# A change to a kernel

A Trainium2 kernel in raw Bass. Each change is traced through the code before it is run; then its result is given, and at the end why.

## The inputs

From the reference program:

~~~python
kernel_name = 'mk_prb_d1_jaxref_r8_6e9a6e'
~~~

The reference program's inputs, by name, type and shape:

~~~text
L0_attn_x: float32 [16, 256, 256]
L0_attn_wq: float32 [256, 256]
L0_attn_wk: float32 [256, 256]
L0_attn_wv: float32 [256, 256]
L0_attn_wo: float32 [256, 256]
L0_attn_fq1_w: float32 [16, 16]
L0_attn_fq1_b: float32 [16]
L0_attn_fq2_w: float32 [16, 16]
L0_attn_fq2_b: float32 [16]
L0_attn_fk1_w: float32 [16, 16]
L0_attn_fk1_b: float32 [16]
L0_attn_fk2_w: float32 [16, 16]
L0_attn_fk2_b: float32 [16]
L0_attn_norm_w: float32 [16]
L0_ffn_router_w: float32 [8, 256]
L0_ffn_gate_w: float32 [8, 512, 256]
L0_ffn_up_w: float32 [8, 512, 256]
L0_ffn_down_w: float32 [8, 256, 512]
~~~

## The kernel

This version passes the check below. Parts that the changes do not touch are left out, as marked.

~~~python
from contextlib import ExitStack
import concourse.bass as bass
from concourse import mybir
from concourse.alu_op_type import AluOpType as ALU
F32 = mybir.dt.float32
F32R = mybir.dt.float32r
BF16 = mybir.dt.bfloat16
I32 = mybir.dt.int32
U32 = mybir.dt.uint32
ACT = mybir.ActivationFunctionType
X_AXIS = mybir.AxisListType.X
P = 128
NT = 4096
D = 256
KC = D // P
BLK = 512
NBLK = NT // BLK
TT = BLK // P
DK = 16
HH = P // DK
PAIRS = HH // 2
NE = 8
NI = 512
IC = NI // P
TOP_P = 0.9
LN_EPS = 1e-5
RMS_EPS = 1e-5
AUG = D + NE
FT = 256
SUB = FT // P
MAX_TILES = NT // FT
WE = KC * NI * 2 + IC * D
# ... lines 33 to 40 stand in the diff
    def link(self, ins):
        ins.then_inc(self.sem, 1)
        self.n += 1
        self.eng.wait_ge(self.sem, self.n if self.base is None else self.base + self.n)
def build(nc, x, wqk_nat, small, wvr, wo, wffn, out):
    ctx = ExitStack()
    with ctx:
# ... lines 48 to 57 left out
        ident = sb("ident", [P, P])
        head_mask = sb("head_mask", [P, HH, DK])
        head_mean = sb("head_mean", [P, P])
        causal = sb("causal", [P, P])
        before = sb("before", [P, P], BF16)
        ones_bf = sb("ones_bf", [P, P], BF16)
# ... lines 64 to 66 left out
        lower_e = sb("lower_e", [P, NE, NE])
        parity = sb("parity", [P, 2])
        parity_b = sb("parity_b", [P, 2])
        eps = sb("eps", [P, 1])
        bq2 = sb("bq2", [P, 1])
        smalls = sb("smalls", [P, 4 * DK + 5])
        wqk_hi = sb("wqk_hi", [P, 4, KC, D], F32R)
        wqk_lo = sb("wqk_lo", [P, 4, KC, D], F32R)
        wvr_hi = sb("wvr_hi", [P, KC, AUG], F32R)
        wvr_lo = sb("wvr_lo", [P, KC, AUG], F32R)
# ... lines 77 to 85 left out
        idx_acc = sb("idx_acc", [P, NE, 2, NT // P])
# ... lines 87 to 92 left out
        stats = sb1("stats", [P, TT, 6])
# ... lines 94 to 98 left out
        ln_o = sb1("ln_o", [P, 2, BLK])
        slot_i = sb1("slot_i", [P, TT, NE], I32)
        lo_i = sb1("lo_i", [P, TT, NE], I32)
        xna = sb1("xna", [P, TT, AUG])
        xT_hi = sb1("xT_hi", [P, KC, BLK], F32R)
        xT_lo = sb1("xT_lo", [P, KC, BLK], F32R)
        t2q = sb1("t2q", [P, 2, BLK])
        t2k = sb1("t2k", [P, 2, 2, BLK])
        q = sb1("q", [P, 2, BLK])
        kz = sb1("kz", [P, 2, 2, BLK])
        kf = sb1("kf", [P, 2, 2, P])
        k_tok = sb1("k_tok", [P, 2, 2, P])
        kv = sb1("kv", [P, 2, 2, P])
        vz = sb1("vz", [P, TT, 2 * PAIRS, 4, DK])
        s_sb = sb1("s_sb", [P, NS, 4, P])
        sq = sb1("sq", [P, 2, BLK])
        rstd_o = sb1("rstd_o", [P, 2, BLK])
        on = sb1("on", [P, 2, BLK])
# ... lines 117 to 121 left out
        mx = sb1("mx", [P, TT])
        ls = sb1("ls", [P, TT, NE])
        ex = sb1("ex", [P, TT, NE])
        sm = sb1("sm", [P, TT])
        pr = sb1("pr", [P, TT, NE])
        c_gt = sb1("c_gt", [P, TT, NE, NE])
        c_eq = sb1("c_eq", [P, TT, NE, NE])
        cum = sb1("cum", [P, TT, NE])
        keep = sb1("keep", [P, TT, NE])
        sel = sb1("sel", [P, TT, NE], BF16)
        slot = sb1("slot", [P, TT, NE])
        slot_lo = sb1("slot_lo", [P, TT, NE])
        slot_hi = sb1("slot_hi", [P, TT, NE])
        oh_lo = sb1("oh_lo", [P, TT * NE, P], BF16)
# ... lines 136 to 151 left out
        h_lo = sb2("h_lo", [P, IC, FT], F32R)
        ybuf = sb2("ybuf", [P, SUB, D])
        w_tok = sb2("w_tok", [P, (NE * MAX_TILES + 1) * SUB * NE])
# ... lines 155 to 166 stand in the diff
                 "wt_ok scattered pool_gate dve_gate pe_gate")
# ... lines 168 to 174 stand in the diff
         wt_ok, scattered, pool_gate, dve_gate, pe_gate) = [sems[n] for n in names.split()]
        nat = w_raw[:, 0:2 * KC * D].rearrange("p (m c k) -> p m c k", m=2, c=KC)
        wvr_raw = w_raw[:, 2 * KC * D:2 * KC * D + KC * AUG].rearrange("p (c k) -> p c k", c=KC)
        wo_raw = w_raw[:, 2 * KC * D + KC * AUG:3 * KC * D + KC * AUG].rearrange("p (c k) -> p c k", c=KC)
        down0 = 2 * KC * NI
# ... lines 180 to 183 left out
        def _(sp):
            sp.dma_start(xa[:, :, :], x_blk[0]).then_inc(x_in, DMA)
            sp.dma_start(smalls[:, :], small).then_inc(loads, DMA)
            sp.dma_start(nat, wqk_nat).then_inc(natural, DMA)
            sp.dma_start(wvr_raw, wvr).then_inc(loads, DMA)
            sp.dma_start(wo_raw, wo).then_inc(loads, DMA)
            sp.wait_ge(split_ok, 2)
            sp.dma_start(w_raw[:, :], wffn[0]).then_inc(w_in, DMA)
            def block_step(s, last):
# ... lines 193 to 203 stand in the diff
            block_step(NBLK - 1, True)
            for e in range(1, NE):
                sp.wait_ge(wsplit, PIECES * e)
                sp.dma_start(w_raw[:, :], wffn[e]).then_inc(w_in, DMA)
        @block.gpsimd
        def _(pool):
            g = nc.gpsimd
            g.memset(ident[:, :], 0.0).then_inc(pool_step, 1)
            g.memset(head_mask[:, :, :], 1.0).then_inc(pool_step, 1)
            g.memset(causal[:, :], 1.0).then_inc(pool_step, 1)
            g.memset(before[:, :], 1.0).then_inc(pool_step, 1)
            g.memset(lower_e[:, :, :], 1.0).then_inc(pool_step, 1)
# ... lines 216 to 218 left out
            g.affine_select(out=head_mask[:, :, :], in_=head_mask[:, :, :], compare_op=ALU.is_ge, fill=0.0,
                            base=0, pattern=[[-DK, HH], [0, DK]], channel_multiplier=1).then_inc(pool_step, 1)
# ... lines 221 to 227 left out
            g.affine_select(out=head_mask[:, :, :], in_=head_mask[:, :, :], compare_op=ALU.is_ge, fill=0.0,
                            base=DK - 1, pattern=[[DK, HH], [0, DK]], channel_multiplier=-1).then_inc(pool_step, 1)
# ... lines 230 to 242 left out
            g.memset(vz[:, :, :, :, :], 0.0)
            g.memset(yout[:, :, :], 0.0).then_inc(yout_free, DMA)
            g.tensor_scalar(head_mean[:, :], head_mask[:, :, :].rearrange("p h d -> p (h d)"), 1.0 / DK, None,
                            ALU.mult).then_inc(masks, 1)
            b_reg = pool.alloc_register("pool_base")
# ... lines 248 to 254 stand in the diff
            def block_step(s, last):
                chain = Chain(pool, pool_step, pool.snap(b_reg))
                pool.wait_ge(slot_ok, s + 1)
                pool.sem_inc(pool_gate, 1)
                g.tensor_scalar(oh_rhs[:, :, 0, :], oh_hi[:, :, :], part[:, 0:1], None, ALU.mult)
# ... lines 260 to 266 left out
                for half in range(2):
                    pool.wait_ge(onhi_ok, 2 * s + half + 1)
                    g.tensor_tensor(on_lo[:, half, :], on[:, half, :], on_hi[:, half, :].bitcast(F32),
                                    ALU.subtract).then_inc(onlo_ok, 1)
# ... lines 271 to 283 left out
            step = pool.alloc_register("pool_steps")
            pool.reg_mov(step, b_reg)
            def link(ins):
                ins.then_inc(pool_step, 1)
                pool.wait_ge(pool_step, pool.snap(step) + 1)
                pool.reg_add(step, step, 1)
                pool.sem_inc(pool_gate, 1)
# ... lines 291 to 364 left out
        def _(act):
            a = nc.scalar
            for f in range(4):
                act.wait_ge(fused_ps, f + 1)
                a.activation(wqk_hi[:, f, :, :].rearrange("p c n -> p (c n)"), A[f][:, :], ACT.Copy).then_inc(setup_act, 1)
            def token_rstd(s):
                act.wait_ge(var_ok, s + 1)
                a.activation(ln_x[:, :], var_eps[:, :], ACT.Ln).then_inc(ln_x_ok, 1)
                act.wait_ge(ln_x_ok, s + 1)
# ... lines 374 to 380 stand in the diff
                act.wait_ge(on_ok, 2 * s + half + 1)
                a.activation(on_hi[:, half, :], on[:, half, :], ACT.Copy).then_inc(onhi_ok, 1)
# ... lines 383 to 424 stand in the diff
            done = act.alloc_register("act_tiles")
            act.reg_mov(done, 0)
            def tokens_hi(n):
                act.wait_ge(xg_free, n + 2)
                a.activation(gT_hi[:, :, :].rearrange("p c t -> p (c t)"), A[0][:, :], ACT.Copy).then_inc(ghi_ok, 1)
            tokens_hi(0)
            with act.Fori(0, NE // 2) as ep:
                for par in range(2):
                    n = act.value_load(n_tiles[0:1, bass.ds(ep * 2 + par, 1)], min_val=1, max_val=MAX_TILES)
                    with act.Fori(0, n):
                        t = act.snap(done, min_val=0, max_val=NE * MAX_TILES - 1)
                        for ic in range(IC):
# ... lines 437 to 439 left out
                            a.activation(h_hi[:, ic, :], h[:, ic, :], ACT.Copy).then_inc(hhi_ok, 1)
# ... lines 441 to 443 left out
                        a.activation(ybuf[:, 0, :], O[0][:, 0:D], ACT.Copy,
                                     scale=w_tok[:, bass.ds(t * (SUB * NE) + (ep * 2 + par), 1)]).then_inc(ya_ok, 1)
                        act.reg_add(done, done, 1)
        @block.vector
        def _(dve):
# ... lines 449 to 452 left out
            for f in range(4):
                v.tensor_tensor(feat[:, f, :].rearrange("p (h d) -> p h d", h=HH), head_mask[:, :, :],
                                smalls[:, f * DK:(f + 1) * DK].unsqueeze(1).to_broadcast([P, HH, DK]),
                                ALU.mult).then_inc(feat_ok, 1)
            for par in range(2):
                last = v.tensor_reduce(parity[:, par:par + 1], head_mask[:, par:HH:2, 0:1].rearrange("p h d -> p d h"),
                                       axis=X_AXIS, op=ALU.add)
# ... lines 460 to 468 left out
            v.tensor_tensor(wvr_lo[:, :, :], wvr_raw, wvr_hi[:, :, :].bitcast(F32), ALU.subtract)
            v.tensor_tensor(wo_lo[:, :, :], wo_raw, wo_hi[:, :, :].bitcast(F32), ALU.subtract).then_inc(split_ok, 1)
            for f in range(4):
                dve.wait_ge(setup_act, f + 1)
# ... lines 473 to 479 stand in the diff
                dve.wait_ge(x_in, DMA * s + DMA)
                for t in range(TT):
                    last = v.bn_stats(stats[:, t, :], xa[:, t, :])
                chain.link(last)
                dve.sem_inc(dve_gate, 1)
                for t in range(TT):
                    last = v.bn_aggr(mv[:, t, :], stats[:, t, :])
                chain.link(last)
                v.tensor_scalar(var_eps[:, :], mv[:, :, 1], LN_EPS, None, ALU.add).then_inc(var_ok, 1)
            def norm_refine(s, chain):
                dve.wait_ge(rs0_ok, s + 1)
# ... lines 491 to 494 left out
            def norm_apply(s, first=False):
                if not first:
                    dve.wait_ge(table_in, DMA * s)
                    dve.wait_ge(xt_ps, KC * s)
                for t in range(TT):
# ... lines 500 to 523 stand in the diff
                                causal[:, :].unsqueeze(1).to_broadcast([P, 4, P]), ALU.mult).then_inc(s_ok, 1)
            def softmax_head(s, chain):
                dve.wait_ge(lg_ok, s + 1)
                chain.link(v.tensor_reduce(mx[:, :], lg[:, :, :], axis=X_AXIS, op=ALU.max))
                v.tensor_tensor(ls[:, :, :], lg[:, :, :], mx[:, :].unsqueeze(2).to_broadcast([P, TT, NE]),
                                ALU.subtract).then_inc(ls_ok, 1)
            def softmax_tail(s, chain):
                dve.wait_ge(ex_ok, s + 1)
                chain.link(v.tensor_reduce(sm[:, :], ex[:, :, :], axis=X_AXIS, op=ALU.add))
# ... lines 533 to 558 stand in the diff
                                           from_end[:, :].unsqueeze(2).to_broadcast([P, TT, NE]), ALU.mult))
                dve.wait_ge(rank_ok, s + 1)
                chain.link(v.tensor_tensor(slot[:, :, :], slot[:, :, :], keep[:, :, :], ALU.add))
                chain.link(v.tensor_copy(slot_i[:, :, :], slot[:, :, :]))
                chain.link(v.tensor_scalar(lo_i[:, :, :], slot_i[:, :, :], P - 1, None, ALU.bitwise_and))
                chain.link(v.tensor_copy(slot_lo[:, :, :], lo_i[:, :, :]))
                chain.link(v.tensor_tensor(slot_hi[:, :, :], slot[:, :, :], slot_lo[:, :, :], ALU.subtract))
                n = TT * NE
                hi = slot_hi[:, :, :].rearrange("p t e -> p (t e)")
                v.tensor_tensor(oh_hi[:, :, :], hi_iota[:, :].unsqueeze(1).to_broadcast([P, n, NT // P]),
                                hi.unsqueeze(2).to_broadcast([P, n, NT // P]), ALU.is_equal).then_inc(slot_ok, 1)
                v.tensor_scalar(from_end[:, :], from_end[:, :], float(-BLK), None, ALU.add)
                chain.link(v.tensor_copy(base[:, 0, :], base[:, TT, :]))
            def one_hot(s, t):
                ins = v.tensor_tensor(oh_lo[:, t * NE:(t + 1) * NE, :], lo_iota[:, :].unsqueeze(1).to_broadcast([P, NE, P]),
                                      slot_lo[:, t, :].unsqueeze(2).to_broadcast([P, NE, P]), ALU.is_equal)
                if t == TT - 1:
                    ins.then_inc(lo_ok, 1)
            def head_norm(s, half, chain):
                dve.wait_ge(ro_ok, 2 * s + half + 1)
# ... lines 579 to 643 stand in the diff
                                              ALU.mult, ALU.add))
            v.tensor_copy(idx_all[:, :], idx_f[:, :, :].rearrange("p e n -> p (e n)"))
            chain.link(v.tensor_scalar(cum[0:1, 0, :], base[0:1, 0, :], float(FT - 1), None, ALU.add))
            chain.link(v.tensor_copy(cnt_i[:, :], cum[0:1, 0, :]))
# ... lines 648 to 656 left out
            def tokens_lo(n):
                dve.wait_ge(ghi_ok, n + 1)
                v.tensor_tensor(gT_lo[:, :, :].rearrange("p c t -> p (c t)"), A[0][:, :],
                                gT_hi[:, :, :].rearrange("p c t -> p (c t)").bitcast(F32), ALU.subtract).then_inc(glo_ok, 1)
                v.tensor_copy(w_tok[:, bass.ds(n * (SUB * NE), SUB * NE)].rearrange("p (a e) -> p a e", a=SUB),
                              xg[:, :, D:AUG]).then_inc(wt_ok, 1)
            tokens_lo(0)
            with dve.Fori(0, NE // 2) as ep:
                for par in range(2):
                    n = dve.value_load(n_tiles[0:1, bass.ds(ep * 2 + par, 1)], min_val=1, max_val=MAX_TILES)
                    with dve.Fori(0, n):
                        t = dve.snap(done, min_val=0, max_val=NE * MAX_TILES - 1)
                        for ic in range(IC):
# ... lines 670 to 672 left out
                            v.tensor_tensor(h_lo[:, ic, :], h[:, ic, :], h_hi[:, ic, :].bitcast(F32),
                                            ALU.subtract).then_inc(hlo_ok, 1)
# ... lines 675 to 677 left out
                        v.tensor_scalar(ybuf[:, 1, :], O[1][:, 0:D],
                                        w_tok[:, bass.ds(t * (SUB * NE) + (NE + par) + ep * 2, 1)], None,
                                        ALU.mult).then_inc(yd_ok, 1)
                        dve.reg_add(done, done, 1)
        @block.tensor
        def _(pe):
            mm = nc.tensor.matmul
            def product(out_ap, l_hi, l_lo, r_hi, r_lo, n, k):
                mm(out_ap, l_hi, r_hi, start=(k == 0), stop=False)
                mm(out_ap, l_hi, r_lo, start=False, stop=False)
                return mm(out_ap, l_lo, r_hi, start=False, stop=(k == n - 1))
# ... lines 689 to 696 left out
            pe.wait_ge(fused_ps, 4)
            pe.nop().then_inc(split_ok, 1)
            pe.wait_ge(fused_ok, 4)
# ... lines 700 to 767 stand in the diff
                pe.wait_ge(onlo_ok, 2 * s + 2)
                for t in range(TT):
                    tok = slice(t * P, (t + 1) * P)
                    for half in range(2):
                        o = product(O[t // 2][:, t % 2 * D:(t % 2 + 1) * D], on_hi[:, half, tok], on_lo[:, half, tok],
                                    wo_hi[:, half, :], wo_lo[:, half, :], 2, half)
# ... lines 774 to 826 stand in the diff
            block_step(NBLK - 1, True)
# ... lines 828 to 834 stand in the diff
                pe.wait_ge(gathered, n * (SUB * DMA) + SUB * DMA)
                for c in range(KC):
                    for sub in range(SUB):
                        last = nc.tensor.transpose(A[0][:, c * FT + sub * P:c * FT + (sub + 1) * P],
# ... lines 839 to 842 left out
            with pe.Fori(0, NE // 2) as ep:
                for par in range(2):
# ... lines 845 to 847 left out
                    with pe.Fori(0, n):
# ... lines 849 to 861 left out
                        for ic in range(IC):
                            pe.wait_ge(hlo_ok, t * IC + (ic + 1))
                            w = slice(down0 + ic * D, down0 + (ic + 1) * D)
                            for sub in range(SUB):
                                tok = slice(sub * P, (sub + 1) * P)
# ... lines 867 to 899 left out
~~~

## The check

Each version is built for the chip and then run in the instruction-level simulator with its race detector on. The run must end, and the outputs must be finite and agree with the reference within bounds. A version can fail by a data race, a semaphore race, a deadlock, NaN or inf, wrong values, a read of memory that it has not written, or a refusal by the build. The simulator fills memory that was never written with NaN and refuses most reads of bytes that still belong to an earlier tile. The race detector takes semaphore waits and drains, with what follows from them, as order. Queue order serves between TensorE's matmuls and transposes, except in the row-tile case below; on another engine it does not order a compute instruction's write after an earlier compute instruction's read, whatever the distance. It also counts as data races, when nothing orders them, two engines on one PSUM bank and 32-partition quadrant, reads included; two matmuls from different row tiles of one tiling mode into one bank and quadrant; and two Pool instructions in which different Q7 cores both read or both write the same 16 partitions, the cores being counted from each operand's start partition. A wait on an engine's compute instruction covers its earlier compute instructions. Most reads of SBUF or PSUM bytes last written under another tensor's name are refused, padding included.

## Change 1, to the kernel above

~~~diff
--- before.py
+++ after.py
@@ -33,8 +33,10 @@
 PIECES = 4
 PW = WE // PIECES
 NGROUP = 2 * 2 * PAIRS
-NS = 4
+NS = 3
 DMA = 16
+def group(i):
+    return i // (2 * PAIRS), i // PAIRS % 2, i % PAIRS
 class Chain:
     def __init__(self, eng, sem, base=None):
         self.eng, self.sem, self.base, self.n = eng, sem, base, 0
@@ -155,12 +157,19 @@
         A_all = ps("A_all", [P, 4, 512])
         A = [A_all[:, i, :] for i in range(4)]
         S = [ps(f"S{i}", [P, 512]) for i in range(2)]
-        scores_banks = S + A[0:2]
+        q_banks = [(A[0], S[1]), (A[1], S[0])]
+        k_banks = [(A[2], A[3]), (A[0], S[1])]
         values_banks = [A[2], A[3], A[0], A[1]]
+        idx_bank = S[0]
+        scores_banks = [S[1], S[0], A[0]]
+        kt_bank, kv_bank = A[2], A[3]
+        rank_bank = A[1]
+        ms_banks = [A[1], S[0]]
+        xt_banks = [A[2], A[3]]
         O = [ps(f"O{i}", [P, 512]) for i in range(2)]
         names = ("loads natural masks feat_ok fused_ps fused_ok split_ok setup_dve setup_act "
                  "x_in xn_ok xt_ps xhi_ok xlo_ok lg_ok proj_ps t2_ok qk_ok v_ps v_ok kf_ok kt_ps kt_ok kv_ps kv_ok "
-                 "s_ps s_ok pv_ps sq_ok ms_ps ro_ok var_ok rs0_ok ln_x_ok ln_o_ok on_ok onhi_ok onlo_ok wo_ps o_free xr_in yout_free y_ok "
+                 "s_ps s_ok pv_ps sq_ok ms_ps ro_ok var_ok rs0_ok ln_x_ok ln_o_ok on_ok onhi_ok onlo_ok wo_ps xr_in yout_free y_ok "
                  "ls_ok ex_ok sel_ok rank_ps rank_ok slot_ok lo_ok oh_ok idx_ps idx_ok w_ok table_in "
                  "dve_step pool_step act_step tab_ok w_in wsplit w_free "
                  "gi_step gathered xg_free ghi_ok glo_ok gu_ps silu_ok h_free hhi_ok hlo_ok y_ps ya_ok yd_ok "
@@ -168,7 +177,7 @@
         sems = {n: sem(n) for n in names.split()}
         (loads, natural, masks, feat_ok, fused_ps, fused_ok, split_ok, setup_dve, setup_act,
          x_in, xn_ok, xt_ps, xhi_ok, xlo_ok, lg_ok, proj_ps, t2_ok, qk_ok, v_ps, v_ok, kf_ok, kt_ps, kt_ok, kv_ps, kv_ok,
-         s_ps, s_ok, pv_ps, sq_ok, ms_ps, ro_ok, var_ok, rs0_ok, ln_x_ok, ln_o_ok, on_ok, onhi_ok, onlo_ok, wo_ps, o_free, xr_in, yout_free, y_ok,
+         s_ps, s_ok, pv_ps, sq_ok, ms_ps, ro_ok, var_ok, rs0_ok, ln_x_ok, ln_o_ok, on_ok, onhi_ok, onlo_ok, wo_ps, xr_in, yout_free, y_ok,
          ls_ok, ex_ok, sel_ok, rank_ps, rank_ok, slot_ok, lo_ok, oh_ok, idx_ps, idx_ok, w_ok, table_in,
          dve_step, pool_step, act_step, tab_ok, w_in, wsplit, w_free,
          gi_step, gathered, xg_free, ghi_ok, glo_ok, gu_ps, silu_ok, h_free, hhi_ok, hlo_ok, y_ps, ya_ok, yd_ok,
@@ -193,11 +202,11 @@
                 if not last:
                     sp.wait_ge(xn_ok, s + 1)
                     sp.dma_start(xa[:, :, :], x_blk[s + 1]).then_inc(x_in, DMA)
-                sp.wait_ge(o_free, 2 * s + 2)
+                sp.wait_ge(y_ok, 2 * s + 2)
                 sp.dma_start(xr[:, :, :], x_blk[s]).then_inc(xr_in, DMA)
                 sp.wait_ge(w_ok, s + 1)
                 sp.dma_start(table_blk[s], xna[:, :, :]).then_inc(table_in, DMA)
-                sp.wait_ge(y_ok, 2 * s + 2)
+                sp.wait_ge(y_ok, 2 * s + 4)
                 sp.dma_start(out_blk[s], yout[:, :, :]).then_inc(yout_free, DMA)
             with sp.Fori(0, NBLK - 1) as s:
                 block_step(s, False)
@@ -248,7 +257,7 @@
             pool.reg_mov(b_reg, 11)
             def first_keys(s):
                 for half in range(2):
-                    pool.wait_ge(qk_ok, 6 * s + 3 * half + 3)
+                    pool.wait_ge(qk_ok, 6 * s + (2, 6)[half])
                     first = [kz[:, half, par, :].rearrange("p (b c m) -> p b c m", b=2, c=2)[:, :, 0, :]
                              for par in range(2)]
                     g.tensor_tensor(kf[:, half, :, :], first[0], first[1], ALU.add).then_inc(kf_ok, 1)
@@ -374,7 +383,7 @@
                 a.activation(rstd_x[:, :], ln_x[:, :], ACT.Exp, scale=-0.5).then_inc(rs0_ok, 1)
             def head_rstd(s, half):
                 act.wait_ge(ms_ps, 2 * s + half + 1)
-                a.activation(ln_o[:, half, :], A[3 - half][:, :], ACT.Ln, bias=eps[:, 0:1]).then_inc(ln_o_ok, 1)
+                a.activation(ln_o[:, half, :], ms_banks[half][:, :], ACT.Ln, bias=eps[:, 0:1]).then_inc(ln_o_ok, 1)
                 act.wait_ge(ln_o_ok, 2 * s + half + 1)
                 a.activation(rstd_o[:, half, :], ln_o[:, half, :], ACT.Exp, scale=-0.5).then_inc(ro_ok, 1)
             def heads_hi(s, half):
@@ -383,42 +392,56 @@
             def front(s):
                 for c in range(KC):
                     act.wait_ge(xt_ps, KC * s + c + 1)
-                    a.activation(xT_hi[:, c, :], S[c][:, :], ACT.Copy).then_inc(xhi_ok, 1)
-            def second_maps(s):
-                for half in range(2):
-                    act.wait_ge(proj_ps, 4 * s + 2 * half + 1)
-                    a.activation(t2q[:, half, :], A[1][:, :], ACT.Identity, bias=bq2[:, 0:1],
-                                 scale=DK ** -0.5).then_inc(t2_ok, 1)
-                    act.wait_ge(proj_ps, 4 * s + 2 * half + 2)
-                    for par in range(2):
-                        a.activation(t2k[:, half, par, :], A[3][:, :], ACT.Identity, bias=parity_b[:, par:par + 1],
-                                     scale=parity[:, par:par + 1]).then_inc(t2_ok, 1)
+                    a.activation(xT_hi[:, c, :], xt_banks[c][:, :], ACT.Copy).then_inc(xhi_ok, 1)
+            def keys2(s, half):
+                act.wait_ge(proj_ps, 4 * s + (1, 4)[half])
+                for par in range(2):
+                    a.activation(t2k[:, half, par, :], k_banks[half][1][:, :], ACT.Identity, bias=parity_b[:, par:par + 1],
+                                 scale=parity[:, par:par + 1]).then_inc(t2_ok, 1)
+            def queries2(s, half):
+                act.wait_ge(proj_ps, 4 * s + half + 2)
+                a.activation(t2q[:, half, :], q_banks[half][1][:, :], ACT.Identity, bias=bq2[:, 0:1],
+                             scale=DK ** -0.5).then_inc(t2_ok, 1)
+            def values_out(s, t):
+                act.wait_ge(v_ps, TT * s + t + 1)
+                a.activation(vz[:, t, :, 0:4:3, :], values_banks[t][:, 0:D].rearrange("p (g e d) -> p g e d", e=2, d=DK),
+                             ACT.Copy).then_inc(v_ok, 1)
             def block_step(s, last):
-                for t in range(TT):
-                    act.wait_ge(v_ps, TT * s + t + 1)
-                    a.activation(vz[:, t, :, 0:4:3, :], values_banks[t][:, 0:D].rearrange("p (g e d) -> p g e d", e=2, d=DK),
-                                 ACT.Copy).then_inc(v_ok, 1)
-                act.wait_ge(kt_ps, s + 1)
-                a.activation(k_tok[:, :, :, :].rearrange("p a b m -> p (a b m)"), A[2][:, :], ACT.Copy).then_inc(kt_ok, 1)
+                values_out(s, 2)
+                values_out(s, 3)
                 act.wait_ge(ls_ok, s + 1)
                 a.activation(ex[:, :, :], ls[:, :, :], ACT.Exp).then_inc(ex_ok, 1)
+                act.wait_ge(kt_ps, s + 1)
+                a.activation(k_tok[:, :, :, :].rearrange("p a b m -> p (a b m)"), kt_bank[:, :], ACT.Copy).then_inc(kt_ok, 1)
                 if not last:
                     token_rstd(s + 1)
                 act.wait_ge(pv_ps, NGROUP * s + NGROUP // 2)
                 a.activation(sq[:, 0, :], O[0][:, :], ACT.Square).then_inc(sq_ok, 1)
                 head_rstd(s, 0)
+                if not last:
+                    front(s + 1)
                 heads_hi(s, 0)
-                if not last:
-                    front(s + 1)
                 act.wait_ge(pv_ps, NGROUP * s + NGROUP)
                 a.activation(sq[:, 1, :], O[1][:, :], ACT.Square).then_inc(sq_ok, 1)
+                if not last:
+                    keys2(s + 1, 0)
                 head_rstd(s, 1)
+                if not last:
+                    queries2(s + 1, 0)
                 heads_hi(s, 1)
                 if not last:
-                    second_maps(s + 1)
+                    queries2(s + 1, 1)
+                    keys2(s + 1, 1)
+                    values_out(s + 1, 0)
+                    values_out(s + 1, 1)
             token_rstd(0)
             front(0)
-            second_maps(0)
+            keys2(0, 0)
+            queries2(0, 0)
+            queries2(0, 1)
+            keys2(0, 1)
+            values_out(0, 0)
+            values_out(0, 1)
             with act.Fori(0, NBLK - 1) as s:
                 block_step(s, False)
             block_step(NBLK - 1, True)
@@ -473,7 +496,8 @@
                 last = v.tensor_tensor(wqk_lo[:, f, :, :].rearrange("p c n -> p (c n)"), A[f][:, :],
                                        wqk_hi[:, f, :, :].rearrange("p c n -> p (c n)").bitcast(F32), ALU.subtract)
                 last.then_inc(fused_ok, 1)
-            v.memset(mx[:, :], 0.0).then_inc(o_free, 2)
+            v.memset(mx[:, :], 0.0).then_inc(y_ok, 2)
+            v.memset(sm[:, :], 0.0).then_inc(idx_ok, 1)
             chain_reg = dve.alloc_register("dve_base")
             dve.reg_mov(chain_reg, 0)
             def norm_stats(s, chain):
@@ -500,24 +524,23 @@
                     last = v.tensor_scalar(xna[:, t, 0:D], xa[:, t, :], mv[:, t, 0:1], rstd_x[:, t:t + 1],
                                            ALU.subtract, ALU.mult)
                 last.then_inc(xn_ok, 1)
-            def front_tail(s):
-                for c in range(KC):
-                    dve.wait_ge(xhi_ok, KC * s + c + 1)
-                    v.tensor_tensor(xT_lo[:, c, :], S[c][:, :], xT_hi[:, c, :].bitcast(F32), ALU.subtract).then_inc(xlo_ok, 1)
+            def tokens_low(s, c):
+                dve.wait_ge(xhi_ok, KC * s + c + 1)
+                v.tensor_tensor(xT_lo[:, c, :], xt_banks[c][:, :], xT_hi[:, c, :].bitcast(F32), ALU.subtract).then_inc(xlo_ok, 1)
             def logits_out(s):
                 dve.wait_ge(v_ok, TT * s + 2)
                 v.tensor_copy(lg[:, 0:2, :], A_all[:, 2:4, D:AUG])
                 dve.wait_ge(v_ok, TT * s + 4)
                 v.tensor_copy(lg[:, 2:4, :], A_all[:, 0:2, D:AUG]).then_inc(lg_ok, 1)
-            def queries_keys(s):
-                for half in range(2):
-                    dve.wait_ge(t2_ok, 6 * s + 3 * half + 1)
-                    v.scalar_tensor_tensor(q[:, half, :], A[0][:, :], smalls[:, 4 * DK:4 * DK + 1], t2q[:, half, :],
-                                           ALU.add, ALU.mult).then_inc(qk_ok, 1)
-                    for par in range(2):
-                        dve.wait_ge(t2_ok, 6 * s + 3 * half + 2 + par)
-                        v.scalar_tensor_tensor(kz[:, half, par, :], A[2][:, :], smalls[:, 4 * DK + 2:4 * DK + 3],
-                                               t2k[:, half, par, :], ALU.add, ALU.mult).then_inc(qk_ok, 1)
+            def queries(s, half):
+                dve.wait_ge(t2_ok, 6 * s + half + 3)
+                v.scalar_tensor_tensor(q[:, half, :], q_banks[half][0][:, :], smalls[:, 4 * DK:4 * DK + 1], t2q[:, half, :],
+                                       ALU.add, ALU.mult).then_inc(qk_ok, 1)
+            def keys(s, half):
+                for par in range(2):
+                    dve.wait_ge(t2_ok, 6 * s + (1, 5)[half] + par)
+                    v.scalar_tensor_tensor(kz[:, half, par, :], k_banks[half][0][:, :], smalls[:, 4 * DK + 2:4 * DK + 3],
+                                           t2k[:, half, par, :], ALU.add, ALU.mult).then_inc(qk_ok, 1)
             def masked_scores(s, i):
                 dve.wait_ge(s_ps, NGROUP * s + i + 1)
                 v.tensor_tensor(s_sb[:, i % NS, :, :], scores_banks[i % NS][:, :].rearrange("p (n c) -> p n c", n=4),
@@ -533,26 +556,28 @@
                 chain.link(v.reciprocal(sm[:, :], sm[:, :]))
                 chain.link(v.tensor_tensor(pr[:, :, :], ex[:, :, :], sm[:, :].unsqueeze(2).to_broadcast([P, TT, NE]),
                                            ALU.mult))
-            def ranked_before(chain):
+            def choose(s, step, chain):
                 pf = pr[:, :, :].unsqueeze(2).to_broadcast([P, TT, NE, NE])
                 pe = pr[:, :, :].unsqueeze(3).to_broadcast([P, TT, NE, NE])
-                v.tensor_tensor(c_gt[:, :, :, :], pf, pe, ALU.is_gt)
-                chain.link(v.tensor_tensor(c_eq[:, :, :, :], pf, pe, ALU.is_equal))
-                chain.link(v.tensor_tensor(c_eq[:, :, :, :], c_eq[:, :, :, :],
-                                           lower_e[:, :, :].unsqueeze(1).to_broadcast([P, TT, NE, NE]), ALU.mult))
-                chain.link(v.tensor_tensor(c_gt[:, :, :, :], c_gt[:, :, :, :], c_eq[:, :, :, :], ALU.add))
-                chain.link(v.tensor_tensor(c_gt[:, :, :, :], c_gt[:, :, :, :], pf, ALU.mult))
-            def choose(s, chain):
-                chain.link(v.tensor_reduce(cum[:, :, :], c_gt[:, :, :, :], axis=X_AXIS, op=ALU.add))
-                chain.link(v.tensor_scalar(keep[:, :, :], cum[:, :, :], TOP_P, None, ALU.is_le))
-                v.tensor_copy(sel[:, :, :], keep[:, :, :]).then_inc(sel_ok, 1)
-                v.tensor_tensor(xna[:, :, D:AUG], pr[:, :, :], keep[:, :, :], ALU.mult).then_inc(w_ok, 1)
+                if step == 0:
+                    v.tensor_tensor(c_gt[:, :, :, :], pf, pe, ALU.is_gt)
+                    chain.link(v.tensor_tensor(c_eq[:, :, :, :], pf, pe, ALU.is_equal))
+                if step == 1:
+                    chain.link(v.tensor_tensor(c_eq[:, :, :, :], c_eq[:, :, :, :],
+                                               lower_e[:, :, :].unsqueeze(1).to_broadcast([P, TT, NE, NE]), ALU.mult))
+                    chain.link(v.tensor_tensor(c_gt[:, :, :, :], c_gt[:, :, :, :], c_eq[:, :, :, :], ALU.add))
+                if step == 2:
+                    chain.link(v.tensor_tensor(c_gt[:, :, :, :], c_gt[:, :, :, :], pf, ALU.mult))
+                    chain.link(v.tensor_reduce(cum[:, :, :], c_gt[:, :, :, :], axis=X_AXIS, op=ALU.add))
+                    chain.link(v.tensor_scalar(keep[:, :, :], cum[:, :, :], TOP_P, None, ALU.is_le))
+                    v.tensor_copy(sel[:, :, :], keep[:, :, :]).then_inc(sel_ok, 1)
+                    v.tensor_tensor(xna[:, :, D:AUG], pr[:, :, :], keep[:, :, :], ALU.mult).then_inc(w_ok, 1)
             def slots(s, chain):
                 dve.wait_ge(rank_ps, s + 1)
                 for t in range(TT):
                     chain.link(v.tensor_tensor(base[:, t + 1, :], base[:, t, :],
-                                               A[2][:, TT * NE + t * NE:TT * NE + (t + 1) * NE], ALU.add))
-                v.tensor_tensor(slot[:, :, :], A[2][:, 0:TT * NE].rearrange("p (t e) -> p t e", t=TT),
+                                               rank_bank[:, TT * NE + t * NE:TT * NE + (t + 1) * NE], ALU.add))
+                v.tensor_tensor(slot[:, :, :], rank_bank[:, 0:TT * NE].rearrange("p (t e) -> p t e", t=TT),
                                 base[:, 0:TT, :], ALU.add).then_inc(rank_ok, 1)
                 chain.link(v.tensor_scalar(keep[:, :, :], keep[:, :, :], -1.0, 1.0, ALU.mult, ALU.add))
                 chain.link(v.tensor_tensor(keep[:, :, :], keep[:, :, :],
@@ -579,65 +604,70 @@
                 v.tensor_tensor(on[:, half, :], O[half][:, :], rstd_o[:, half, :], ALU.mult).then_inc(on_ok, 1)
             def block_step(s, last):
                 chain = Chain(dve, dve_step, dve.snap(chain_reg))
+                if not last:
+                    norm_stats(s + 1, chain)
                 logits_out(s)
+                softmax_head(s, chain)
                 for i in range(NGROUP):
                     masked_scores(s, i)
-                    if i == 1:
+                    if i == 0:
+                        softmax_tail(s, chain)
+                    if i == 2:
                         dve.wait_ge(kv_ps, s + 1)
                         v.tensor_tensor(kv[:, :, :, :].rearrange("p a b m -> p (a b) m"),
-                                        A[3][:, :].rearrange("p (n m) -> p n m", n=4),
+                                        kv_bank[:, :].rearrange("p (n m) -> p n m", n=4),
                                         head_mask[:, :, :].rearrange("p h d -> p (h d)").unsqueeze(1).to_broadcast([P, 4, P]),
                                         ALU.mult).then_inc(kv_ok, 1)
-                    if i == 2:
-                        softmax_head(s, chain)
-                    if i == 3:
-                        softmax_tail(s, chain)
-                    if i == 4:
-                        ranked_before(chain)
-                    if i == 5:
-                        choose(s, chain)
+                    if i in (1, 3, 4):
+                        choose(s, (1, 3, 4).index(i), chain)
                     if i == 6 and not last:
-                        norm_stats(s + 1, chain)
-                    if i == 7:
-                        slots(s, chain)
-                    if i == 8 and not last:
                         norm_refine(s + 1, chain)
-                    if 9 <= i < 9 + TT:
-                        one_hot(s, i - 9)
-                    if i == 13 and not last:
+                    if i == 9 and not last:
                         norm_apply(s + 1)
-                    if i == 14:
-                        head_norm(s, 0, chain)
-                if not last:
-                    front_tail(s + 1)
-                dve.wait_ge(idx_ps, s + 1)
-                v.tensor_tensor(idx_acc[:, :, :, :].rearrange("p e a n -> p (e a n)"),
-                                A[3][:, :], idx_acc[:, :, :, :].rearrange("p e a n -> p (e a n)"),
-                                ALU.add).then_inc(idx_ok, 1)
+                    if 13 <= i < 13 + KC and not last:
+                        tokens_low(s + 1, i - 13)
+                head_norm(s, 0, chain)
+                if not last:
+                    keys(s + 1, 0)
+                slots(s, chain)
                 head_norm(s, 1, chain)
                 if not last:
-                    queries_keys(s + 1)
+                    queries(s + 1, 0)
+                one_hot(s, 0)
+                if not last:
+                    queries(s + 1, 1)
+                one_hot(s, 1)
+                if not last:
+                    keys(s + 1, 1)
+                one_hot(s, 2)
+                one_hot(s, 3)
                 dve.wait_ge(xr_in, DMA * s + DMA)
                 dve.wait_ge(yout_free, DMA * s + DMA)
                 for i in range(2):
                     dve.wait_ge(wo_ps, 2 * s + i + 1)
                     v.tensor_tensor(yout[:, 2 * i:2 * i + 2, :], O[i][:, :].rearrange("p (t d) -> p t d", t=2),
                                     xr[:, 2 * i:2 * i + 2, :], ALU.add).then_inc(y_ok, 1)
-                chain.link(v.memset(stats[:, 0, 0:1], 0.0))
-                v.memset(stats[:, 0, 1:2], 0.0).then_inc(o_free, 2)
+                dve.wait_ge(idx_ps, s + 1)
+                v.tensor_tensor(idx_acc[:, :, :, :].rearrange("p e a n -> p (e a n)"),
+                                idx_bank[:, :], idx_acc[:, :, :, :].rearrange("p e a n -> p (e a n)"),
+                                ALU.add).then_inc(idx_ok, 1)
                 dve.reg_add(chain_reg, chain_reg, chain.n)
             chain = Chain(dve, dve_step, None)
             norm_stats(0, chain)
             norm_refine(0, chain)
             norm_apply(0, True)
-            front_tail(0)
-            queries_keys(0)
+            for c in range(KC):
+                tokens_low(0, c)
+            keys(0, 0)
+            queries(0, 0)
+            queries(0, 1)
+            keys(0, 1)
             dve.reg_mov(chain_reg, chain.n)
             with dve.Fori(0, NBLK - 1) as s:
                 block_step(s, False)
             block_step(NBLK - 1, True)
             chain = Chain(dve, dve_step, dve.snap(chain_reg))
-            dve.wait_ge(idx_ok, NBLK)
+            dve.wait_ge(idx_ok, NBLK + 1)
             dve.wait_ge(table_in, DMA * NBLK)
             dve.wait_ge(yout_free, DMA * (NBLK + 1))
             chain.link(v.scalar_tensor_tensor(idx_f[:, :, :], idx_acc[:, :, 1, :], float(P), idx_acc[:, :, 0, :],
@@ -700,68 +730,73 @@
             def transposes(s, c):
                 pe.wait_ge(xn_ok, s + 1)
                 for t in range(TT):
-                    last = nc.tensor.transpose(S[c][:, t * P:(t + 1) * P], xna[:, t, c * P:(c + 1) * P], ident[:, :])
+                    last = nc.tensor.transpose(xt_banks[c][:, t * P:(t + 1) * P], xna[:, t, c * P:(c + 1) * P], ident[:, :])
                 last.then_inc(xt_ps, 1)
             def project(bank, f, half):
                 w = slice(half * P, (half + 1) * P)
                 for c in range(KC):
                     last = product(bank[:, :], wqk_hi[:, f, c, w], wqk_lo[:, f, c, w], xT_hi[:, c, :], xT_lo[:, c, :], KC, c)
                 return last
+            def values_logits(s, t):
+                tok = slice(t * P, (t + 1) * P)
+                for c in range(KC):
+                    o = product(values_banks[t][:, 0:AUG], xT_hi[:, c, tok], xT_lo[:, c, tok],
+                                wvr_hi[:, c, :], wvr_lo[:, c, :], KC, c)
+                o.then_inc(v_ps, 1)
             def projections(s, first=False):
-                pe.wait_ge(xlo_ok, KC * s + KC)
-                for half in range(2):
-                    if half == 1:
-                        pe.wait_ge(qk_ok, 6 * s + 1)
-                    project(A[0], 0, half)
-                    project(A[1], 1, half).then_inc(proj_ps, 1)
-                    if half == 1:
-                        pe.wait_ge(qk_ok, 6 * s + 3)
-                    elif not first:
-                        pe.wait_ge(ln_o_ok, 2 * s)
-                        pe.wait_ge(idx_ok, s)
-                    project(A[2], 2, half)
-                    project(A[3], 3, half).then_inc(proj_ps, 1)
+                project(q_banks[0][0], 0, 0)
+                if not first:
+                    mean_squares(s - 1, 1)
+                project(q_banks[0][1], 1, 0).then_inc(proj_ps, 1)
+                if not first:
+                    pe.wait_ge(rank_ok, s)
+                    pe.wait_ge(ln_o_ok, 2 * s)
+                for f in range(2):
+                    last = project(q_banks[1][f], f, 1)
+                last.then_inc(proj_ps, 1)
+                pe.wait_ge(qk_ok, 6 * s + 3)
+                for f in range(2):
+                    last = project(k_banks[1][f], 2 + f, 1)
+                last.then_inc(proj_ps, 1)
+                for t in range(2):
+                    values_logits(s, t)
             def scores(s, i):
-                half, b, g = i // 8, i // 4 % 2, i % 4
-                if i % 8 == 0:
-                    pe.wait_ge(qk_ok, 6 * s + 3 * half + 3)
+                half, chunk, g = group(i)
                 rows = slice(32 * g, 32 * g + 32)
-                for t in range(2):
-                    tok = slice((2 * b + t) * P, (2 * b + t + 1) * P)
-                    for par in range(2):
-                        n = 2 * t + par
-                        last = mm(scores_banks[i % NS][:, n * P:(n + 1) * P], kz[rows, half, par, tok], q[rows, half, tok],
-                                  start=True, stop=True, tile_position=(32 * g, 0))
+                for n in range(4):
+                    t, par = n // 2 * 2 + chunk, n % 2
+                    tok = slice(t * P, (t + 1) * P)
+                    last = mm(scores_banks[i % NS][:, n * P:(n + 1) * P], kz[rows, half, par, tok], q[rows, half, tok],
+                              start=True, stop=True, tile_position=(32 * g, 0))
                 last.then_inc(s_ps, 1)
             def values(s, i):
-                half, b, g = i // 8, i // 4 % 2, i % 4
+                half, chunk, g = group(i)
                 if i == 0:
-                    pe.wait_ge(kv_ok, s + 1)
-                    pe.wait_ge(o_free, 2 * s + 2)
-                if i % 4 == 0:
-                    tok = slice((2 * b + 1) * P, (2 * b + 2) * P)
-                    mm(O[half][:, tok], kv[:, half, b, :], q[:, half, tok], start=True, stop=True, skip_group_check=True)
+                    pe.wait_ge(y_ok, 2 * s + 2)
+                if chunk == 1 and g == 0:
+                    if half == 0:
+                        pe.wait_ge(kv_ok, s + 1)
+                    for b in range(2):
+                        second = slice((2 * b + 1) * P, (2 * b + 2) * P)
+                        mm(O[half][:, second], kv[:, half, b, :], q[:, half, second], start=False, stop=True,
+                           skip_group_check=True)
                 pe.wait_ge(s_ok, NGROUP * s + i + 1)
-                for t in range(2):
-                    tok = slice((2 * b + t) * P, (2 * b + t + 1) * P)
-                    for par in range(2):
-                        w = vz[:, 2 * b + t, half * PAIRS + g, 2 * par:2 * par + 2, :].rearrange("p a d -> p (a d)")
-                        last = mm(O[half][32 * g:32 * g + 32, tok], w, s_sb[:, i % NS, 2 * t + par, :],
-                                  start=False, stop=True, skip_group_check=True, tile_position=(0, 32 * g))
+                for n in range(4):
+                    t, par = n // 2 * 2 + chunk, n % 2
+                    w = vz[:, t, half * PAIRS + g, 2 * par:2 * par + 2, :].rearrange("p a d -> p (a d)")
+                    last = mm(O[half][32 * g:32 * g + 32, t * P:(t + 1) * P], w, s_sb[:, i % NS, n, :],
+                              start=(chunk == 0 and n == 0), stop=True, skip_group_check=True, tile_position=(0, 32 * g))
                 last.then_inc(pv_ps, 1)
             def mean_squares(s, half):
                 pe.wait_ge(sq_ok, 2 * s + half + 1)
-                if half == 1:
-                    pe.wait_ge(rank_ok, s + 1)
-                mm(A[3 - half][:, :], head_mean[:, :], sq[:, half, :], start=True, stop=True).then_inc(ms_ps, 1)
+                mm(ms_banks[half][:, :], head_mean[:, :], sq[:, half, :], start=True, stop=True).then_inc(ms_ps, 1)
             def slot_tokens(s):
-                pe.wait_ge(ln_o_ok, 2 * s + 1)
                 pe.wait_ge(oh_ok, s + 1)
                 pe.wait_ge(lo_ok, s + 1)
                 for e in range(NE):
                     for t in range(TT):
                         n = t * NE + e
-                        o = mm(A[3][:, e * 64:(e + 1) * 64], oh_lo[:, n, :],
+                        o = mm(idx_bank[:, e * 64:(e + 1) * 64], oh_lo[:, n, :],
                                oh_rhs[:, n, :, :].rearrange("p a n -> p (a n)"), start=(t == 0), stop=(t == TT - 1))
                 o.then_inc(idx_ps, 1)
             def output_projection(s):
@@ -774,53 +809,62 @@
                     if t % 2:
                         o.then_inc(wo_ps, 1)
             def block_step(s, last):
-                for t in range(TT):
-                    tok = slice(t * P, (t + 1) * P)
-                    if t == 0:
-                        pe.wait_ge(qk_ok, 6 * s + 6)
-                    for c in range(KC):
-                        o = product(values_banks[t][:, 0:AUG], xT_hi[:, c, tok], xT_lo[:, c, tok],
-                                    wvr_hi[:, c, :], wvr_lo[:, c, :], KC, c)
-                    o.then_inc(v_ps, 1)
+                pe.wait_ge(qk_ok, 6 * s + 6)
+                for t in range(2, TT):
+                    values_logits(s, t)
                 scores(s, 0)
                 pe.wait_ge(kf_ok, 2 * s + 2)
                 pe.wait_ge(v_ok, TT * s + TT)
                 pe.wait_ge(lg_ok, s + 1)
                 for half in range(2):
                     for b in range(2):
-                        o = nc.tensor.transpose(A[2][:, (2 * half + b) * P:(2 * half + b + 1) * P], kf[:, half, b, :],
+                        o = nc.tensor.transpose(kt_bank[:, (2 * half + b) * P:(2 * half + b + 1) * P], kf[:, half, b, :],
                                                 ident[:, :])
                 o.then_inc(kt_ps, 1)
+                pe.wait_ge(idx_ok, s + 1)
                 scores(s, 1)
                 scores(s, 2)
                 pe.wait_ge(kt_ok, s + 1)
                 for half in range(2):
                     for b in range(2):
                         rhs = vz[:, 2 * b, half * PAIRS:(half + 1) * PAIRS, 0:4:3, :]
-                        o = mm(A[3][:, (2 * half + b) * P:(2 * half + b + 1) * P], k_tok[:, half, b, :], rhs,
+                        o = mm(kv_bank[:, (2 * half + b) * P:(2 * half + b + 1) * P], k_tok[:, half, b, :], rhs,
                                start=True, stop=True)
                 o.then_inc(kv_ps, 1)
-                scores(s, 3)
                 for i in range(NGROUP):
                     values(s, i)
                     if i + NS < NGROUP:
                         scores(s, i + NS)
-                    if i == 3:
-                        pe.wait_ge(sel_ok, s + 1)
-                        chosen = sel[:, :, :].rearrange("p t e -> p (t e)")
-                        mm(A[2][:, 0:TT * NE], before[:, :], chosen, start=True, stop=True)
-                        mm(A[2][:, TT * NE:2 * TT * NE], ones_bf[:, :], chosen, start=True, stop=True).then_inc(rank_ps, 1)
                     if i == 9:
                         mean_squares(s, 0)
-                    if 12 <= i < 12 + KC and not last:
-                        transposes(s + 1, i - 12)
+                    if 10 <= i < 10 + KC and not last:
+                        transposes(s + 1, i - 10)
+                    if i == 12:
+                        pe.wait_ge(sel_ok, s + 1)
+                        pe.wait_ge(ln_o_ok, 2 * s + 1)
+                        chosen = sel[:, :, :].rearrange("p t e -> p (t e)")
+                        mm(rank_bank[:, 0:TT * NE], before[:, :], chosen, start=True, stop=True)
+                        mm(rank_bank[:, TT * NE:2 * TT * NE], ones_bf[:, :], chosen, start=True, stop=True).then_inc(rank_ps, 1)
+                    if i == 14 and not last:
+                        first_half_keys(s + 1)
+                if not last:
+                    projections(s + 1)
+                else:
+                    mean_squares(s, 1)
+                output_projection(s)
+                if last:
+                    pe.wait_ge(ln_o_ok, 2 * s + 2)
+                else:
+                    pe.wait_ge(qk_ok, 6 * s + 10)
                 slot_tokens(s)
-                mean_squares(s, 1)
-                if not last:
-                    projections(s + 1)
-                output_projection(s)
+            def first_half_keys(s):
+                pe.wait_ge(xlo_ok, KC * s + KC)
+                for f in range(2):
+                    last = project(k_banks[0][f], 2 + f, 0)
+                last.then_inc(proj_ps, 1)
             for c in range(KC):
                 transposes(0, c)
+            first_half_keys(0)
             projections(0, True)
             with pe.Fori(0, NBLK - 1) as s:
                 block_step(s, False)
@@ -828,7 +872,7 @@
             pe.nop().then_inc(xg_free, 1)
             pe.nop().then_inc(w_free, 1)
             pe.wait_ge(tab_ok, 1)
-            pe.wait_ge(o_free, 2 * NBLK + 2)
+            pe.wait_ge(y_ok, 2 * NBLK + 2)
             done = pe.alloc_register("pe_tiles")
             pe.reg_mov(done, 0)
             def tokens(n):
~~~

### Trace

1. The diff in order.
- `NS` goes 4→3, and `group(i)` gives (half, chunk, g).
- Banks are renamed: scores S1,S0,A0; q (A0,S1),(A1,S0); k (A2,A3),(A0,S1); kt A2, kv A3, rank A1, ms A1/S0, xt A2/A3, idx S0.
- `o_free` goes; `y_ok` takes its uses. Pool `first_keys` counts become (2,6).
- ACT: `keys2`, `queries2`, `values_out`, and a new order.
- DVE: `y_ok` is seeded with 2 and `idx_ok` with 1; `tokens_low`, `queries`, `keys`, a split `choose`, and a new block order.
- PE: values 0 and 1 move into `projections`; new `first_half_keys`; `start` flags in `values`; rank at i=12; `slot_tokens` last.

2. Counts for q and k. PE raises `proj_ps` for k0, q0, q1, k1 as 1..4; ACT waits (1,4) and half+2, which agree. ACT raises `t2_ok` k0:1,2; q0:3; q1:4; k1:5,6; DVE waits (1,5)+par and half+3. DVE raises `qk_ok` in that same order, so Pool's 2 and 6 mean both parities of a half. In the loop the DVE order `keys(s+1,0)`, `queries 0`, `queries 1`, `keys 1` is the same. The counts close.

3. Seeds. `y_ok` is 2 after the memset, then 2 per block. At s=0 SP's `2*s+2` passes at once, and the output's `2*s+4` needs both adds of block 0. At the end PE needs 2·8+2=18, exactly the total. `idx_ok`: 1 plus one per block; PE needs s+1, DVE at the end NBLK+1=9. All increments of each come from DVE, so no two sources compete for a wait.

4. Banks at the join of blocks. Does `project(q_banks[0][0])` (A0) collide with DVE reading scores? `values` 15 waited `s_ok` 16s+16, covering all score reads in S1, S0 and A0. `mean_squares(s,1)` in S0 follows too. q1 in A1/S0 waits `rank_ok` s+1 (all `rank_bank` reads, since that instruction is the last) and `ln_o_ok` 2s+2 (ACT's reads of A1 and S0). k1 in A0/S1 waits `qk_ok` 6(s+1)+3: q0's DVE read, and ACT's through `t2_ok`. Values 0,1 in A2/A3 need k0 consumed; counts 1,2 lie below that 3.

5. Banks inside a block. Values 2,3 in A0/A1 follow `qk_ok` 6s+6. Scores 0 takes S1, whose k1 read by ACT precedes DVE's last key. Scores 2 takes A0 after `lg_ok`. Scores 1 takes S0 after `idx_ok`. kt in A2 and kv in A3 follow `lg_ok`. `mean_squares(s,0)` in A1 follows `lg_ok`; rank in A1 waits `ln_o_ok` 2s+1. Transposes at i=10,11 in A2/A3 follow `kt_ok`, and `kv_ok` waited at i=4. `first_half_keys` there waits `xlo_ok`, after both readers. Slot sums in S0 wait `qk_ok` 6s+10, the q1 read; on the last block `ln_o_ok`. No engine pair meets in a bank.

6. First block: transposes now land in A2/A3, which held the fused weights. `pe.wait_ge(fused_ok, 4)` precedes them, and `fused_ok` comes after DVE's reads, themselves behind `setup_act`.

7. Accumulation bits in O. For g=0, i=0, n=0 sets `start`, clearing bank × quadrant 0. n=1 adds on t=0; n=2 overwrites t=2, as its bits are clear; n=3 adds. At i=4 all four quadrants have been cleared, and the kv products with `start=False` overwrite t=1 and 3, whose bits are clear; chunk 1 then adds. The PSUM page of the Trainium skill says a matmul without `first_mm` overwrites where the bit is clear. Half 1 repeats this at i=8..15 in O[1].
Row tiles: scores i and i+3 share a bank under different g, but `scores(i+3)` comes after `values(i)` waited for that bank's read. Value products all use row 0. The sums are right.

8. Could the engines lock? DVE: `norm_stats(s+1)` needs x_in 16(s+2); SP issues it after `xn_ok` s+1, and its earlier output waited `y_ok` 2s+2, raised in block s-1. Softmax tail after score 0 needs ACT's `ex`, placed before kt on ACT; kv at i=2 needs kt. Of the block's score reads, PE scores 3 needs only `s_ok` 1. `norm_apply` at i=9 needs table_in, raised after `w_ok` at i=4. Transposes at 10 need that `xn_ok`; `tokens_low` at 13 and 14 needs `front`, ahead of `heads_hi` on ACT. PE's `first_half_keys` at 14 needs `tokens_low` 14, whose score 14 was issued at i=11.

9. The tail: `head_norm 0` frees `heads_hi 0`, then square 1, then `keys2`; DVE `keys`, `slots` (rank issued at 12), `head_norm 1` after PE's mean squares. PE q1 needs `rank_ok`, which precedes `head_norm 1` on DVE. `output_projection` needs Pool's `onlo_ok`, with Pool behind `slot_ok`, already raised. `slot_tokens` needs `lo_ok`, before DVE's wait on `wo_ps`; `idx_ps` is awaited last. Pool lines 260-266 and 271-283 are left out, but the printed waits form no cycle.

10. Reuse in SBUF. `s_sb[i%3]`: `s_ps` for i is raised after `values(i-3)`. `keep` in `slots` overwrites what the xna product reads after `sel_ok`; the chained base adds come later and their waits cover it. `mv` at block start: `norm_apply` was covered by `xn_ok`→`xt_ps`→`xhi_ok`. `idx_acc` from block to block: the removed chained memset tied it, but the next block's first link covers the earlier add. `oh_lo`, `oh_hi`, `slot_lo`: `idx_ps` is awaited at block end. `kz` half 0: `proj_ps` comes after scores 15 at i=12; Pool's read through `kf_ok`. `xT_hi`: `xt_ps` follows the value products. `vz` 0,1: `v_ps` follows the last value reads. `ln_o` is ordered through `on_ok`, awaited by `heads_hi`.
`choose` links every producer before its consumer, even split over i=1,3,4.

11. Layout: scores and values use the same t = n//2*2+chunk, and the mask is per 128-chunk. `lg` takes t 0,1 from A2,A3 and 2,3 from A0,A1, as `values_banks` says. Every printed use of `o_free` is replaced. SBUF shrinks.

12. Nothing found on the printed lines. The riskiest new access is S0 shared by scores, mean squares, q1 and slot sums, closed by `pe.wait_ge(qk_ok, 6 * s + 10)` and `pe.wait_ge(idx_ok, s + 1)`. A pass is expected; what remains is the left-out Pool lines.

Verdict before the run: it passes the check (chance of passing: 83 in 100).

### Result

The version passed the check.

## Why change 1 passed

A near version failed with a data race:

~~~text
PsumBankConflict: PSUM bank conflict (core 0): PE WRITE(S1) and the earlier PE WRITE(S1) both use PSUM bank 5, partitions 0-31, and nothing orders them: the earlier instruction is PE instruction #97 and engine PE is only synchronized with PE instructions through #72. PSUM collision: two Tensor Engine matmuls from different row tiles (stationary operands at SBUF partitions 0 and 32, tiling mode 32x128) write the same PSUM bank quadrant (partitions 0-127 and 0-127) without ordering. The PE array runs different row tiles of one tiling mode concurrently; on trn2 this is NRT error 1004 (PSUM_COLLISION) at 4 or more fp32 columns per matmul and silently wrong sums at 1-2 columns.
[cut]
~~~

From that version to this one (the hunks that bear on the fault; 6 others are left out):

~~~diff
--- before.py
+++ after.py
@@ -33,9 +33,9 @@
 PIECES = 4
 PW = WE // PIECES
-NGROUP = 2 * TT * 2
+NGROUP = 2 * 2 * PAIRS
 NS = 3
 DMA = 16
 def group(i):
-    return i // (2 * TT), (0, 2, 1, 3)[i // 2 % TT], i % 2
+    return i // (2 * PAIRS), i // PAIRS % 2, i % PAIRS
 class Chain:
     def __init__(self, eng, sem, base=None):
@@ -764,16 +762,17 @@
                     values_logits(s, t)
             def scores(s, i):
-                half, t, par = group(i)
-                tok = slice(t * P, (t + 1) * P)
-                for g in range(PAIRS):
-                    rows = slice(32 * g, 32 * g + 32)
-                    last = mm(scores_banks[i % NS][:, g * P:(g + 1) * P], kz[rows, half, par, tok], q[rows, half, tok],
+                half, chunk, g = group(i)
+                rows = slice(32 * g, 32 * g + 32)
+                for n in range(4):
+                    t, par = n // 2 * 2 + chunk, n % 2
+                    tok = slice(t * P, (t + 1) * P)
+                    last = mm(scores_banks[i % NS][:, n * P:(n + 1) * P], kz[rows, half, par, tok], q[rows, half, tok],
                               start=True, stop=True, tile_position=(32 * g, 0))
                 last.then_inc(s_ps, 1)
             def values(s, i):
-                half, t, par = group(i)
+                half, chunk, g = group(i)
                 if i == 0:
-                    pe.wait_ge(o_free, 2 * s + 2)
-                if i % (2 * TT) == TT:
+                    pe.wait_ge(y_ok, 2 * s + 2)
+                if chunk == 1 and g == 0:
                     if half == 0:
                         pe.wait_ge(kv_ok, s + 1)
@@ -783,9 +782,9 @@
                            skip_group_check=True)
                 pe.wait_ge(s_ok, NGROUP * s + i + 1)
-                tok = slice(t * P, (t + 1) * P)
-                for g in range(PAIRS):
+                for n in range(4):
+                    t, par = n // 2 * 2 + chunk, n % 2
                     w = vz[:, t, half * PAIRS + g, 2 * par:2 * par + 2, :].rearrange("p a d -> p (a d)")
-                    last = mm(O[half][32 * g:32 * g + 32, tok], w, s_sb[:, i % NS, g, :],
-                              start=(i % (2 * TT) == 0), stop=True, skip_group_check=True, tile_position=(0, 32 * g))
+                    last = mm(O[half][32 * g:32 * g + 32, t * P:(t + 1) * P], w, s_sb[:, i % NS, n, :],
+                              start=(chunk == 0 and n == 0), stop=True, skip_group_check=True, tile_position=(0, 32 * g))
                 last.then_inc(pv_ps, 1)
             def mean_squares(s, half):
~~~

The riskiest place is `scores`: its 32-row operands give each `g` its own row tile, and two row tiles of one tiling mode must not write one PSUM bank and quadrant unordered. That rule is in the check's list, the message and the Trainium skill's PSUM page.

Here `half, chunk, g = group(i)` fixes one `g` per group. The four matmuls of `scores(s, i)` vary only `t` and `par`, so one bank receives them from a single row tile, where TensorE queue order serves. The next group in that bank, i+3, has another `g`. It is issued after `values(s, i)` passed `pe.wait_ge(s_ok, NGROUP * s + i + 1)`, which follows DVE's read, itself behind `s_ps` for i.

The near version ran `for g in range(PAIRS):` inside `scores` with `tile_position=(32 * g, 0)` into one `scores_banks[i % NS]`. The message names S1, stationary partitions 0 and 32, and mode 32x128: likely g=0 and g=1 of group 0, whose bank is `scores_banks[0]`, S1. PE was synchronized only through #72, before #97.

`values` follows the new grouping. Its operands span all 128 rows, and the output's start partition `32 * g` gives the column tile, so its row tile is the same throughout. The kernel before the change also kept one `g` per group.

The trace in hindsight. The forecast was right. Step 7 decided it: scores i and i+3 share a bank under different g, ordered by the wait in `values(i)`. It named that hazard but did not spell out that the four matmuls inside one group share one g, which is what the near version broke. The pass settles in the simulator the bank hand-overs of steps 4 and 5, the accumulation of step 7 and the wait order of steps 8 and 9. Step 9 rested partly on left-out Pool lines, as it said. No chip run is shown.

To carry over. When matmuls of one tiling mode that use part of the rows are regrouped, check that the matmuls put into one PSUM bank and quadrant without a wait or an explicit drain between them share one row tile, and that a change of row tile there follows an explicit drain or a wait that covers the earlier group's matmuls, as the wait on the earlier group's read does here.
